# A change to a kernel

A Trainium2 kernel in raw Bass. Each change is traced through the code before it is run; then its result is given, and at the end why.

## The inputs

The reference program's inputs, by name, type and shape:

~~~text
r_item_emb_d128: float32 [2048, 128]
r_item_id: int32 [2048]
r_likes_level: int32 [2048]
r_views_level: int32 [2048]
r_item_seq: int32 [2048, 50]
L0_rec_item_table: float32 [91718, 128]
L0_rec_cate_table: float32 [11, 128]
L0_rec_mm_w: float32 [128, 128]
L0_rec_mm_b: float32 [128]
L0_rec_mm_ln_g: float32 [128]
L0_rec_mm_ln_b: float32 [128]
L0_rec_aw1: float32 [512, 64]
L0_rec_ab1: float32 [64]
L0_rec_aw2: float32 [64, 1]
L0_rec_ab2: float32 [1]
L0_rec_se_w1: float32 [5, 2]
L0_rec_se_b1: float32 [2]
L0_rec_se_w2: float32 [2, 5]
L0_rec_se_b2: float32 [5]
L0_rec_bil_W: float32 [4, 128, 128]
L0_rec_cross_K: float32 [2, 1920, 1920]
L0_rec_cross_bias: float32 [2, 1920]
L0_rec_w1: float32 [1920, 512]
L0_rec_b1: float32 [512]
L0_rec_ln1g: float32 [512]
L0_rec_ln1b: float32 [512]
L0_rec_w2: float32 [512, 256]
L0_rec_b2: float32 [256]
L0_rec_ln2g: float32 [256]
L0_rec_ln2b: float32 [256]
L0_rec_w3: float32 [256, 1]
L0_rec_b3: float32 [1]
~~~

## The kernel

This version passes the check below. Parts that the changes do not touch are left out, as marked.

~~~python
from contextlib import ExitStack
import concourse.bass as bass
from concourse import mybir
ALU = mybir.AluOpType
ACT = mybir.ActivationFunctionType
AX = mybir.AxisListType
F32 = mybir.dt.float32
F32R = mybir.dt.float32r
I32 = mybir.dt.int32
P = 128
EMB = 128
SEQ = 50
# ... lines 13 to 19 stand in the diff
NB = TPC * P
GRP = 10
SUB = 5
NG = SEQ // GRP
KG = 5
# ... lines 25 to 31 stand in the diff
H1 = 512
H2 = 256
RING = 4
WRING = 6
LOOK = RING - 1
FINAL = 9
SBUFS = 3
BANKS = 2
# ... lines 40 to 45 left out
DMA = 16
ROWS = {}
_at = 0
for _name, _n in (("mm_b", EMB), ("mm_g", EMB), ("mm_lb", EMB), ("ab1", HID), ("aw2", HID), ("b1", H1),
                  ("b2", H2), ("se_w1", 2 * FIELDS), ("se_b1", 2), ("se_w2", 2 * FIELDS), ("se_b2", FIELDS),
# ... lines 51 to 57 left out
for _name, _n in (("g1", 4), ("lb1", 4), ("g2", 2), ("lb2", 2), ("w3", 2 * TPC * TPC), ("cb", 2 * FEATS), ("ab1t", 1), ("aw2h", 2)):
    COLS[_name] = (_at, _at + _n)
    _at += _n
NCOLS = _at
# ... lines 62 to 76 stand in the diff
        self.fc = TILES[chunk - 1] if chunk else 0
# ... lines 78 to 108 stand in the diff
    ins.then_inc(sem, 1)
    eng.wait_ge(sem, 1).then_inc(sem, -1)
def build(nc, idx_d, table_d, cate_d, embT_d, rows_d, cols_d, mmw_d, aw1_d, bil_d, kx_d, w1_d, w2_d, out_d, ntiles):
    assert sum(TILES) == ntiles
    with ExitStack() as ctx:
        def sb(name, shape, dt=F32):
            return ctx.enter_context(nc.sbuf_tensor(name, shape, dt))
        def ps(name, shape):
            return ctx.enter_context(nc.psum_tensor(name, shape, F32))
        def sem(name):
            return ctx.enter_context(nc.semaphore(name))
# ... lines 120 to 122 left out
        xps = flat[:, 0:4 * 512].rearrange("p (k n) -> p k n", n=512)
        mps = xps[:, FCB, :]
        turns = flat[:, TURN * 512:(TURN + 3) * 512]
        tps10 = turns[:, 0:GRP * P]
        tps = turns[:, 0:SUB * P]
# ... lines 128 to 133 left out
        tps2 = spare[:, 0:SUB * P]
        gps2 = spare[:, SUB * P:(SUB + 1) * P]
        x_at = -(-nc.sbuf_base // 32) * 32
        x1f = sb("x1f", [P, TPC, FEATS, P])
        x0f = sb("x0f", [P, TPC, FEATS, P])
# ... lines 139 to 146 stand in the diff
        Wl = nc.alloc_sbuf_tensor_at("Wl", [P, WRING, KG * P], F32R, offset=raw_at)
        Wh = sb("Wh", [P, RING, KG * P], F32R)
        e = sb("e", [P, NG * GRP, EMB])
# ... lines 150 to 153 left out
        S = sb("S", [P, SBUFS, FIELDS, EMB])
# ... lines 155 to 160 left out
        nmax = sb("nmax", [P, NG + 1])
        corr = sb("corr", [P, NG + 1])
# ... lines 163 to 165 left out
        cb = tiny[:, 0:2]
# ... lines 167 to 185 left out
        dn = sb("dn", [P, TPC * H1 // P, P])
# ... lines 187 to 213 left out
        def col(name, k, n=1):
            a, _ = COLS[name]
            return cols[:, a + k:a + k + n]
# ... lines 217 to 222 left out
        idx_in = sem("idx_in")
# ... lines 224 to 229 left out
        img_stored = sem("img_stored")
        img_landed = [sem(f"img_landed{i}") for i in range(SBUFS)]
# ... lines 232 to 237 stand in the diff
        split_free = sem("split_free")
        hi_done = sem("hi_done")
# ... lines 240 to 243 left out
        x_ready = sem("x_ready")
        x0_free = sem("x0_free")
        bank_free = sem("bank_free")
        mm_done = sem("mm_done")
        xnew_ready = sem("xnew_ready")
# ... lines 249 to 251 left out
        e_landed = [sem(f"e_landed{i}") for i in range(NG)]
# ... lines 253 to 266 left out
        sum_done = sem("sum_done")
        scaled = sem("scaled")
# ... lines 269 to 288 left out
        logits_ready = sem("logits_ready")
        lexp_ready = sem("lexp_ready")
# ... lines 291 to 302 stand in the diff
        raw_final = e[:].rearrange("p s d -> p (s d)")
        hi_final = X1h[:].rearrange("p t f b -> p (t f b)")
        lo_final = X1l[:].rearrange("p t f b -> p (t f b)")
        def w1_order(c):
            return [b for b in W1_ORDER if b < TILES[c]]
        def raw_slot(w):
            return w % WRING
# ... lines 310 to 313 left out
        def by_tile(x, c):
            return x.rearrange("p (t b) -> p t b", b=P)[:, 0:TILES[c], :]
        def fresh(c, layer, n):
            return (x1f, x0f)[layer][:, 0:TILES[c], n, :]
        def e_sub(t, g, u, s):
            return e[:, groups(t)[g][0] + 2 * s + u, :]
        def landed(t, g):
            if (t, g) == (LAST, NG):
                return e_last, 2 * TAPER[NG][1] * DMA
            less = 2 * TAPER[NG][1] if g == NG - 1 and t >= LAST else 0
            return e_landed[g], ((t + 1) * GRP - less) * DMA
        block = ctx.enter_context(nc.Block())
        @block.sync
        def _(sp):
            sp.dma_start(idx_all[:, 0, :], idx_d[:, 0, :]).then_inc(idx_first, DMA)
            sp.dma_start(idx_all[:, 1:ntiles, :], idx_d[:, 1:ntiles, :]).then_inc(idx_in, DMA)
            sp.dma_start(dn[:].rearrange("p f b -> p (f b)"), embT_d).then_inc(img_in, DMA)
            sp.dma_start(mmw, mmw_d).then_inc(img_in, DMA)
            sp.dma_start(img_rows.rearrange("p q n -> p (q n)"), rows_d[:, 0:IMG_ROWS]).then_inc(img_in, DMA)
            sp.dma_start(rows[:], rows_d[:, IMG_ROWS:NROWS]).then_inc(consts_in, DMA)
            sp.dma_start(cols[:], cols_d).then_inc(consts_in, DMA)
            sp.dma_start(aw1, aw1_d.rearrange("(q p) n -> p q n", p=P)).then_inc(consts_in, DMA)
# ... lines 336 to 343 stand in the diff
                    for f in range(ENDING, TOTAL):
                        sp.dma_start(final_slot(raw_final, f), source(f)).then_inc(final_landed, DMA)
                if w >= WRING:
                    sp.wait_ge(w_free, 1).then_inc(w_free, -1)
                src = source(w)
                sp.dma_start(raw[:, raw_slot(w), 0:width(w)], src).then_inc(raw_landed[raw_slot(w)], DMA)
            sp.wait_ge(out_stored, CHUNKS * DMA)
        @block.gpsimd
        def _(pool):
# ... lines 353 to 367 left out
                gather(S[:, b, 1, :], cate_d, t, SEQ + 2, feat_landed[b])
            features(0)
            for t in range(ntiles):
                for g, (first, n) in enumerate(groups(t)):
                    if g == 2 and t + 1 < ntiles and t != LAST:
                        if t == 0:
                            pool.wait_ge(idx_in, DMA)
                        features(t + 1)
                    if t:
                        freed = 2 if (t, g) == (LAST + 1, NG - 1) else 0 if (t, g) == (LAST, NG) else 1
                        if freed:
                            pool.wait_ge(e_free, freed).then_inc(e_free, -freed)
# ... lines 380 to 382 left out
                        if t >= AHEAD and (s + 1) % SUB == 0:
                            pool.wait_ge(there, count - (GRP - s - 1) * DMA)
                    if t < AHEAD and g:
                        pool.wait_ge(*landed(t, g - 1))
                if t == LAST:
                    features(t + 1)
        @block.tensor
        def _(pe):
            mm = nc.tensor.matmul
            def images():
                pe.wait_ge(img_in, 3 * DMA)
                for t in range(ntiles):
                    last = mm(xps[:, t // 4, (t % 4) * P:(t % 4 + 1) * P], dn[:, t, :], mmw, start=True, stop=True)
                last.then_inc(img_mm, 1)
            def transposes(t, g):
                pe.wait_ge(*landed(t, g))
                pe.wait_ge(tp_free, 1).then_inc(tp_free, -1)
                for s in range(groups(t)[g][1]):
                    last = nc.tensor.transpose(tps[:, s * P:(s + 1) * P], e_sub(t, g, 0, s), ident[:])
# ... lines 402 to 437 left out
            def head_share(t):
# ... lines 439 to 442 left out
                mm(mps[:, 2 * P:2 * P + 1], tT[:, par, :], avec[:], start=True, stop=True).then_inc(m_ready, 1)
            def tail_turn2(t):
                pe.wait_ge(se_ready, 1).then_inc(se_ready, -1)
                pe.wait_ge(tp2_free, 1).then_inc(tp2_free, -1)
                for f in range(FIELDS):
                    last = nc.tensor.transpose(tps2[:, f * P:(f + 1) * P], S[:, t % SBUFS, f, :], ident[:])
                last.then_inc(tp2_ready, 1)
            def tail_turn(t):
                pe.wait_ge(se_ready, 1).then_inc(se_ready, -1)
                pe.wait_ge(tp_free, 1).then_inc(tp_free, -1)
                for f in range(FIELDS):
                    last = nc.tensor.transpose(tps[:, f * P:(f + 1) * P], S[:, t % SBUFS, f, :], ident[:])
                last.then_inc(tp_ready, 1)
            def tail_bilinear(t):
                pe.wait_ge(seT_ready, 1).then_inc(seT_ready, -1)
                pe.wait_ge(bank4_free, 1).then_inc(bank4_free, -1)
                x = x0f[:, t] if t < TILES[0] else dn
# ... lines 460 to 509 stand in the diff
                    k = kg * KG + i
                    if n == 0:
                        pe.wait_ge(x_ready, 1).then_inc(x_ready, -1)
                    wh, wl = Wh[:, split_slot(w), i * P:(i + 1) * P], Wl[:, low, i * P:(i + 1) * P]
                    m0 = mm(out, wh, Xh[:, 0:T, k, :], start=(k == 0), stop=False)
                    m1 = mm(out, wh, Xl[:, 0:T, k, :], start=False, stop=False)
                    m2 = mm(out, wl, Xh[:, 0:T, k, :], start=False, stop=(k == FEATS - 1))
                    if i == 0:
# ... lines 518 to 525 stand in the diff
                T = TILES[-1]
                for f in range(FINAL):
                    k = FEATS - FINAL + f
                    if b == 0:
                        pe.wait_ge(final_ready, 1).then_inc(final_ready, -1)
                        pe.wait_ge(x_ready, 1).then_inc(x_ready, -1)
                    w = ENDING + f
                    out, xh, xl = xps[:, b, :], X0h[:, b, k, :], X0l[:, b, k, :]
                    mm(out, xh, final_slot(hi_final, w), start=False, stop=False)
                    mm(out, xh, final_slot(lo_final, w), start=False, stop=False)
                    last = mm(out, xl, final_slot(hi_final, w), start=False, stop=(k == FEATS - 1))
                    if k == FEATS - 1:
                        last.then_inc(mm_done, 1)
                    if f == 0 and b > 1:
                        fc_w2(b - 2, b - 2)
# ... lines 541 to 549 stand in the diff
                whole = FEATS - FINAL if c == CHUNKS - 1 else FEATS
                for k, b in [(k, b) for k in range(whole) for b in tiles]:
                    if b == tiles[0]:
                        pe.wait_ge(w_ready, 1).then_inc(w_ready, -1)
                        pe.wait_ge(x_ready, 1).then_inc(x_ready, -1)
                    if k == 0 and b < BANKS:
                        pe.wait_ge(bank_free, 1).then_inc(bank_free, -1)
                    elif k == 0 and b == FCB:
# ... lines 558 to 564 stand in the diff
                    m0 = mm(out, xh, Wh[:, s, 0:H1], start=(k == 0), stop=False)
                    m1 = mm(out, xh, Wl[:, low, 0:H1], start=False, stop=False)
                    m2 = mm(out, xl, Wh[:, s, 0:H1], start=False, stop=(k == FEATS - 1))
                    if b == tiles[0]:
                        m0.then_inc(split_free, 1)
                        if c + 1 < CHUNKS and k:
                            m1.then_inc(x0_free, 1)
                    if b == tiles[1]:
                        m0.then_inc(w_free, 1)
                    if k == FEATS - 1 and b == tiles[0]:
                        m2.then_inc(mm_done, 1)
                if c + 1 < CHUNKS:
                    m2.then_inc(mm_done, 1)
            def fc_turn1(j, bank=FCB):
                pe.wait_ge(h1n_ready, 1).then_inc(h1n_ready, -1)
                if bank == FCB:
# ... lines 581 to 591 left out
            def fc_turn2(js, bank=FCB):
# ... lines 593 to 595 left out
                for k in range(H2 // P):
                    for i, j in enumerate(js):
                        at = (len(js) * k + i) * P
# ... lines 599 to 609 left out
            def opening_step(p):
                if p.summed:
                    pe.wait_ge(hscore_free, 1).then_inc(hscore_free, -1)
                    score(hscore2, groups(p.summed[0])[p.summed[1]][1])
                if p.open:
                    hidden(False, groups(p.open[0])[p.open[1]][1])
                if p.pair is not None:
                    tail_bilinear(p.pair)
                if p.lift is not None:
                    tail_turn2(p.lift)
                if p.grp:
                    transposes(*p.grp)
                    transposes2(*p.grp, p.swing is not None)
                elif p.swing is not None:
                    head_turn()
                if p.share is not None:
# ... lines 626 to 632 stand in the diff
                    hidden()
                if p.pair is not None:
# ... lines 635 to 641 stand in the diff
                    fc_turn2(pairs(T)[0])
                if T > 2 and k == T + 4:
# ... lines 644 to 650 stand in the diff
                    head_share(p.share)
                if p.open:
                    score()
                if p.lift is not None:
                    tail_turn(p.lift)
            images()
            pe.wait_ge(ident_ok, 1)
            pe.wait_ge(consts_ok, 1)
            for p in opening:
# ... lines 660 to 665 stand in the diff
                w1_products(c)
            T = TILES[-1]
# ... lines 668 to 678 left out
        @block.scalar
        def _(act):
            af = nc.scalar.activation
            def done(ins):
                link(act, act_done, ins)
            def images():
                act.wait_ge(img_var, 1).then_inc(img_var, -1)
                af(img_sd, img_mv[:, :, 1], ACT.Sqrt, bias=eps[:]).then_inc(img_sd_ready, 1)
                act.wait_ge(img_norm, 1).then_inc(img_norm, -1)
                flat = dn[:].rearrange("p t n -> p (t n)")
                af(flat, flat, ACT.Gelu).then_inc(img_gelu, 1)
                act.wait_ge(img_gelu, 1).then_inc(img_gelu, -1)
                act.dma_start(img_d.rearrange("t p n -> p t n"), dn[:]).then_inc(img_stored, DMA)
# ... lines 692 to 707 left out
            def copy_eT2(swing, n):
                act.wait_ge(tp2_ready, 1).then_inc(tp2_ready, -1)
                act.wait_ge(eT_free, 1).then_inc(eT_free, -1)
                if swing is not None:
                    af(tT[:, swing % 2, :], gps2, ACT.Copy).then_inc(tT_ready, 1)
# ... lines 713 to 720 left out
            def exps(t, g):
                first, n = groups(t)[g]
                act.wait_ge(sc_ready, 1).then_inc(sc_ready, -1)
                if g:
                    af(corr[:, g:g + 1], nmax[:, g - 1:g], ACT.Exp, scale=-1.0, bias=nmax[:, g:g + 1])
                done(af(pw[:, g % 2, 0:2 * n], sc[:, first:first + 2 * n], ACT.Exp, bias=nmax[:, g:g + 1], accum_out=gsum[:, g:g + 1]))
                act.sem_inc(p_ready, 1)
            def weigh(t, g):
                first, n = groups(t)[g]
                for s in range(2 * n):
                    x = e[:, first + s, :]
                    last = af(x, x, ACT.Copy, scale=pw[:, g % 2, s:s + 1])
                last.then_inc(weighed, 1)
            def tail_gate():
                act.wait_ge(gate_ready, 1).then_inc(gate_ready, -1)
                af(g5[:], g5[:], ACT.Exp, scale=-1.0).then_inc(gexp_ready, 1)
# ... lines 737 to 749 stand in the diff
            def tail_store(t):
                act.wait_ge(dn_full, 1).then_inc(dn_full, -1)
                act.dma_start(dnn_d[t], dn[:, 0:FEATS, :]).then_inc(dnn_stored, DMA)
# ... lines 753 to 759 stand in the diff
                if w == ENDING:
                    act.wait_ge(final_landed, FINAL * DMA)
                af(final_slot(hi_final, w), final_slot(raw_final, w), ACT.Copy).then_inc(hi_done, 1)
            def rows_load(c):
                act.wait_ge(x1_free, 1).then_inc(x1_free, -1)
                act.wait_ge(dnn_stored, DMA * (BASE[c] + TILES[c] - TILES[0]))
                for i, (a, b) in enumerate(LOADS):
                    act.dma_start(x1f[:, 0:TILES[c], a:b, :],
                                  dnn_d[BASE[c]:BASE[c] + TILES[c], :, a:b, :].rearrange("t p f b -> p t f b")).then_inc(rows_landed[i], DMA)
            def r_hi(c, k):
# ... lines 770 to 772 left out
                act.wait_ge(x0_free, 1).then_inc(x0_free, -1)
                T = TILES[c]
                af(X0h[:, 0:T, k, :], x1f[:, 0:T, k, :], ACT.Copy).then_inc(hi_done, 1)
            def x_hi(c, layer, n):
                act.wait_ge(xnew_ready, 1).then_inc(xnew_ready, -1)
                Xh = X1h if layer == 0 else X0h
                af(Xh[:, 0:TILES[c], n, :], fresh(c, layer, n), ACT.Copy).then_inc(xhi_done, 1)
            def fc_sd(T):
                act.wait_ge(fvar_ready, 1).then_inc(fvar_ready, -1)
                af(fsd[:, 0:T], fmv[:, 0:T, 1], ACT.Sqrt, bias=eps[:]).then_inc(fsd_ready, 1)
            def fc_sd1(j):
                act.wait_ge(fvar_ready, 1).then_inc(fvar_ready, -1)
                af(fsd[:, j:j + 1], fmv[:, j, 1:2], ACT.Sqrt, bias=eps[:]).then_inc(fsd_ready, 1)
# ... lines 786 to 793 left out
            def fc_gelu2(js, bank=FCB):
# ... lines 795 to 800 left out
                if bank == FCB:
                    act.sem_inc(bank4_free, 1)
                act.sem_inc(g_ready, 1)
            def fc_exp(c):
# ... lines 805 to 808 left out
                done(af(probs[0:T, :], mps[0:T, 0:P], ACT.Exp, scale=-1.0, bias=neg_b3[0:T, :]))
# ... lines 810 to 813 left out
                act.dma_start(out_d[BASE[c]:BASE[c] + TILES[c], :], probs[0:TILES[c], :]).then_inc(out_stored, DMA)
# ... lines 815 to 822 stand in the diff
                if p.lift is not None:
                    tail_copy(p.lift, opened=True)
                if p.grp:
                    n = groups(p.grp[0])[p.grp[1]][1]
                    copy_eT(n)
                    copy_eT2(p.swing, n)
                elif p.swing is not None:
# ... lines 830 to 833 left out
                if p.gate is not None:
                    tail_gate()
            def step(p):
                c, k, T = p.chunk, p.k, p.fc
                if c and k == 0:
                    r_hi(c, FEATS - 1)
                if T and k == T + 6:
                    fc_exp(c - 1)
                if T and k == T + 7:
# ... lines 843 to 861 stand in the diff
                    copy_tT(p.swing)
                if T and k == T + 3:
# ... lines 864 to 878 stand in the diff
                            final_hi(f)
                    else:
                        if k == 0:
                            rows_load(c + 1)
                        for r in SPLITS.get(k, ()):
# ... lines 884 to 888 left out
            act.wait_ge(consts_ok, 1).then_inc(consts_ok, -1)
# ... lines 890 to 895 stand in the diff
                w1_stage(c)
# ... lines 897 to 917 left out
        def _(dve):
            v = nc.vector
            def done(ins):
                link(dve, dve_done, ins)
            def images():
# ... lines 923 to 940 left out
                v.tensor_tensor(dn[:], dn[:], wide(2), ALU.add).then_inc(img_norm, 1)
# ... lines 942 to 962 left out
            def times_target(t, n=SUB):
                par = t % 2
                dve.wait_ge(eT_ready, 2).then_inc(eT_ready, -2)
                if n == SUB:
                    v.tensor_tensor(teT[:].rearrange("p u (s b) -> p (u s) b", b=P), eT[:].rearrange("p u (s b) -> p (u s) b", b=P),
                                    tT[:, par:par + 1, :].to_broadcast([P, GRP, P]), ALU.mult).then_inc(te_ready, 1)
# ... lines 969 to 979 left out
            def softmax_max(t, g, scores=hscore):
# ... lines 981 to 990 left out
                v.tensor_scalar(nmax[:, g:g + 1], gmax[:], -1.0, before, ALU.mult, ALU.min).then_inc(sc_ready, 1)
# ... lines 992 to 1011 left out
            def tail_fold(t):
# ... lines 1013 to 1019 left out
                done(v.scalar_tensor_tensor(out=se10[:].rearrange("p (f j) -> p f j", j=2),
                                            in0=se2[:].rearrange("p (o j) -> p o j", o=1).to_broadcast([P, FIELDS, 2]),
                                            scalar=0.0, in1=w2v, op0=ALU.max, op1=ALU.mult))
                done(v.tensor_reduce(g5[:], se10[:].rearrange("p (f j) -> p f j", j=2), AX.X, ALU.add))
                done(v.tensor_tensor(g5[:], g5[:], row("se_b2"), ALU.add))
                dve.sem_inc(gate_ready, 1)
            def tail_gate_apply(t):
                b = t % SBUFS
                dve.wait_ge(gexp_ready, 1).then_inc(gexp_ready, -1)
                done(v.tensor_scalar(g5[:], g5[:], 1.0, None, ALU.add))
                done(v.reciprocal(g5[:], g5[:]))
                done(v.tensor_tensor(S[:, b, :, :], S[:, b, :, :],
                                     g5[:].rearrange("p (f o) -> p f o", o=1).to_broadcast([P, FIELDS, EMB]), ALU.mult))
                dve.sem_inc(se_ready, 1)
# ... lines 1034 to 1041 stand in the diff
                    v.tensor_tensor(x[:, at:at + n, :], x[:, i + 1:FIELDS, :],
                                    mps[:, i * P:(i + 1) * P].rearrange("p (o b) -> p o b", o=1).to_broadcast([P, n, P]),
                                    ALU.mult).then_inc(dve_done, 1)
# ... lines 1045 to 1054 stand in the diff
                v.tensor_tensor(Wl[:, rs, 0:n], raw[:, rs, 0:n], Wh[:, slot, 0:n].bitcast(F32),
                                ALU.subtract).then_inc(lo_done, 1)
# ... lines 1057 to 1063 left out
            def r_lo(c, k):
                T = TILES[c]
# ... lines 1066 to 1103 stand in the diff
                if layer == 1:
                    done(v.tensor_tensor(xn, xn, X1h[:, 0:T, n, :].bitcast(F32), ALU.add))
                    done(v.tensor_tensor(xn, xn, X1l[:, 0:T, n, :].bitcast(F32), ALU.add))
                dve.sem_inc(xnew_ready, 1)
# ... lines 1108 to 1124 stand in the diff
                done(v.bn_aggr(fmv[:, j, :], fstats[:]))
            def fc_rstd(T):
                dve.wait_ge(fsd_ready, 1).then_inc(fsd_ready, -1)
                done(v.reciprocal(frstd[:, 0:T], fsd[:, 0:T]))
            def fc_norm(j, x):
                return v.tensor_scalar(x, x, fmv[:, j, 0:1], frstd[:, j:j + 1], ALU.subtract, ALU.mult)
# ... lines 1131 to 1134 left out
            def fc_bias2(j, bank=FCB):
                dve.wait_ge(fmm_ready, 1).then_inc(fmm_ready, -1)
                done(v.tensor_tensor(h2(j), xps[:, bank, 0:H2], row("b2"), ALU.add))
                if bank == FCB:
# ... lines 1139 to 1150 left out
            def h1_bias(b):
                done(v.tensor_tensor(h1[:, b, :], xps[:, b, :], row("b1"), ALU.add))
                dve.sem_inc(bank_free if b < BANKS else bank4_free if b == FCB else tp_free, 1)
            def h1_rest(c):
                dve.wait_ge(mm_done, 1).then_inc(mm_done, -1)
                for b in w1_order(c)[1:]:
                    h1_bias(b)
            def opening_step(p):
# ... lines 1159 to 1162 left out
                if p.open:
                    hidden_max(p.open[0], groups(p.open[0])[p.open[1]][1])
                if p.grp:
                    times_target(p.grp[0], groups(p.grp[0])[p.grp[1]][1])
                if p.pair is not None:
                    tail_pairs(p.pair)
                for q in p.sums:
                    history(*q)
                if p.fold is not None:
                    tail_fold(p.fold)
                if p.gate is not None:
                    tail_gate_apply(p.gate)
                if p.aim is not None:
# ... lines 1176 to 1200 stand in the diff
                if p.open:
                    hidden_max(p.open[0])
                if p.summed:
# ... lines 1204 to 1219 stand in the diff
                    tail_gate_apply(p.gate)
                if p.fold is not None:
                    tail_fold(p.fold)
                if p.aim is not None:
# ... lines 1224 to 1234 left out
            def w1_stage(c):
                for k in range(FEATS):
# ... lines 1237 to 1240 left out
                    if k == FEATS - 1 and c + 1 < CHUNKS:
                        dve.wait_ge(mm_done, 1).then_inc(mm_done, -1)
# ... lines 1243 to 1253 left out
            dve.sem_inc(bank_free, BANKS)
# ... lines 1255 to 1260 left out
            part = x1f[:, 0, 2, 0:HID]
            done(v.tensor_tensor(part, A02[:, 0:HID], row("aw2"), ALU.mult))
            done(v.tensor_reduce(avec[:], part, AX.X, ALU.add))
            done(v.tensor_tensor(part, row("ab1"), row("aw2"), ALU.mult))
            done(v.tensor_reduce(aconst[:], part, AX.X, ALU.add))
            done(v.tensor_tensor(aconst[:], aconst[:], row("ab2"), ALU.add))
            done(v.tensor_scalar(neg_b3, row("b3"), -1.0, None, ALU.mult))
            done(v.tensor_scalar(row("se_w1"), row("se_w1"), 1.0 / EMB, None, ALU.mult))
            done(v.tensor_copy(A3[:], aw1[:, 3, :]))
            done(v.tensor_tensor(A12[:], aw1[:, 1, :], aw1[:, 2, :], ALU.subtract))
            done(v.tensor_scalar(col("cb", 0, FEATS), col("cb", 0, FEATS), 1.0, None, ALU.add))
            dve.sem_inc(consts_ok, 2)
            dve.wait_ge(idx_first, DMA)
            dve.wait_ge(idx_in, DMA)
# ... lines 1275 to 1280 stand in the diff
                w1_stage(c)
            c, T = CHUNKS - 1, TILES[-1]
# ... lines 1283 to 1285 left out
            def stats1(j):
                dve.wait_ge(mm_done, 1).then_inc(mm_done, -1)
# ... lines 1288 to 1313 left out
def kernel(**inputs):
# ... lines 1315 to 1319 left out
    tiles = batch // P
# ... lines 1321 to 1356 left out
~~~

## The check

Each version is built for the chip and then run in the instruction-level simulator with its race detector on. The run must end, and the outputs must be finite and agree with the reference within bounds. A version can fail by a data race, a semaphore race, a deadlock, NaN or inf, wrong values, a read of memory that it has not written, or a refusal by the build. The simulator fills memory that was never written with NaN and refuses most reads of bytes that still belong to an earlier tile.

## Change 1, to the kernel above

~~~diff
--- before.py
+++ after.py
@@ -13,7 +13,7 @@
 HID = 64
 FIELDS = 5
 FEATS = FIELDS + FIELDS * (FIELDS - 1) // 2
-TILES = (2, 4, 4, 4, 2)
+TILES = (4, 4, 4, 4)
 CHUNKS = len(TILES)
 BASE = tuple(sum(TILES[:c]) for c in range(CHUNKS))
 TPC = max(TILES)
@@ -25,7 +25,8 @@
 UNITS = FEATS // KG
 EVEN = tuple((g * GRP, SUB) for g in range(NG))
 TAPER = EVEN[:NG - 1] + (((NG - 1) * GRP, 3), ((NG - 1) * GRP + 6, 2))
-LAST = TILES[0] - 1
+OPEN = 1
+LAST = OPEN - 1
 AHEAD = TILES[0] + TILES[1]
 def groups(t):
     return TAPER if t == LAST else EVEN
@@ -62,15 +63,39 @@
 BLOCKS = 2 * FEATS * UNITS
 STREAM = BLOCKS + FEATS
 STEPS = 2 * FEATS
+PASSES = TILES[0] - 1
+KEPT = 8
+LOOSE = (FEATS - KEPT) * UNITS
+SHIFT = PASSES * LOOSE - KEPT * UNITS
+WHOLE = SHIFT + FEATS * UNITS
+HALVES = {5: (0, 1), 6: (2, 3), 7: (4, 5), 8: (6, 7)}
+HALVES.update({k: (k - 1,) for k in range(9, FEATS)})
 GROUP_STEPS = {
     4: [[1 + 6 * j + g for g in range(NG)] for j in range(4)],
+    0: [[s + g for g in range(NG)] for s in (1, 8, 14, 20)],
     3: [[1 + 8 * j + g + g // 3 for g in range(NG)] for j in range(3)],
     2: [[1 + 12 * j + 2 * g for g in range(NG)] for j in range(2)],
 }
 class Step:
-    def __init__(self, chunk, k):
+    def __init__(self, chunk, k, early=None):
         self.chunk, self.k = chunk, k
         self.layer, self.n = (None, None) if chunk is None else divmod(k, FEATS)
+        self.solo = early if early is not None else PASSES if chunk == 0 and self.layer == 0 else None
+        self.prev = self.last = None
+        if self.solo is not None:
+            self.last = (self.solo, self.n - 1) if self.n else (self.solo - 1, FEATS - 1) if self.solo else None
+        elif chunk is not None and (chunk, k) == (0, FEATS):
+            self.last = (PASSES, FEATS - 1)
+        elif chunk is not None:
+            self.prev = (chunk, self.layer, self.n - 1) if self.n else (chunk, 0, FEATS - 1) if self.layer else None
+        self.early = early is not None
+        self.split = ()
+        if chunk == 0 and not self.early and self.layer == 0:
+            self.split = HALVES.get(k, ())
+        elif self.prev:
+            self.split = (self.prev[2],)
+        elif (chunk, k) == (0, FEATS):
+            self.split = (FEATS - 1,)
         self.grp = self.open = self.summed = None
         self.fetch = self.aim = self.swing = self.share = self.neg = None
         self.fold = self.gate = self.lift = self.pair = None
@@ -78,31 +103,34 @@
         self.sums = []
 def make_plan():
     lead = 3
-    open_steps = lead + sum(len(groups(t)) for t in range(TILES[0])) + 4
+    open_steps = lead + sum(len(groups(t)) for t in range(OPEN)) + 4
+    early_steps = open_steps + PASSES * FEATS
     plan = [Step(None, k) for k in range(open_steps)]
+    plan += [Step(0, k, a) for a in range(PASSES) for k in range(FEATS)]
     for c in range(CHUNKS):
         plan += [Step(c, k) for k in range(STEPS)]
     where = []
-    for j in range(TILES[0]):
+    for j in range(OPEN):
         where.append([lead + NG * j + g for g in range(len(groups(j)))])
+    where += [[open_steps + FEATS * a + g for g in range(NG)] for a in range(PASSES)]
     for c in range(1, CHUNKS):
-        at = open_steps + STEPS * (c - 1)
-        where += [[at + k for k in ks] for ks in GROUP_STEPS[TILES[c]]]
+        at = early_steps + STEPS * (c - 1)
+        where += [[at + k for k in ks] for ks in GROUP_STEPS[TILES[c] if c > 1 else 0]]
     for t, ks in enumerate(where):
         for g, k in enumerate(ks):
             plan[k].grp = plan[k + 1].open = plan[k + 2].summed = (t, g)
             plan[k + 3 if (t, g) == (LAST, len(ks) - 2) else k + 2].sums.append((t, g))
         s, last = ks[0], ks[-1]
-        if t < TILES[0]:
+        if t < OPEN:
             fetch, aim, swing = max(s - 5, 0), s - 3, s - 2
         else:
             fetch, aim, swing = s - 6, s - 4, s - 1
         plan[fetch].fetch = plan[aim].aim = plan[swing].swing = plan[s - 1].share = plan[s].neg = t
-        gate = last + 2 if t < TILES[0] else last + 3
+        gate = last + 2 if t < OPEN else last + 3
         plan[last + 2].fold = plan[gate].gate = plan[gate + 1].lift = plan[gate + 2].pair = t
         if t >= SBUFS:
             assert fetch > where[t - SBUFS][-1] + (5 if where[t - SBUFS][-1] >= open_steps else 4)
-    return plan[:open_steps], [plan[open_steps + STEPS * c:open_steps + STEPS * (c + 1)] for c in range(CHUNKS)]
+    return plan[:open_steps], plan[open_steps:early_steps], [plan[early_steps + STEPS * c:early_steps + STEPS * (c + 1)] for c in range(CHUNKS)]
 LOADS = ((0, 8), (8, FEATS))
 SPLITS = {4: (0, 1), 5: (2, 3), 6: (4,), 7: (5,), 8: (6,), 9: (7,), 10: (8, 9), 11: (10,), 12: (11,), 13: (12,), 14: (13,)}
 def link(eng, sem, ins):
@@ -139,8 +167,11 @@
         assert nc.sbuf_base == x_at + 8 * TPC * FEATS * P
         X1l = nc.alloc_sbuf_tensor_at("X1l", [P, TPC, FEATS, P], F32R, offset=x_at)
         X0l = nc.alloc_sbuf_tensor_at("X0l", [P, TPC, FEATS, P], F32R, offset=x_at + 4 * TPC * FEATS * P)
-        X0h = sb("X0h", [P, TPC, FEATS, P], F32R)
-        X1h = sb("X1h", [P, TPC, FEATS, P], F32R)
+        kept_at = -(-nc.sbuf_base // 32) * 32
+        kept = sb("kept", [P, KEPT, FEATS, P])
+        assert nc.sbuf_base == kept_at + 8 * TPC * FEATS * P and KEPT == 2 * TPC
+        X1h = nc.alloc_sbuf_tensor_at("X1h", [P, TPC, FEATS, P], F32R, offset=kept_at)
+        X0h = nc.alloc_sbuf_tensor_at("X0h", [P, TPC, FEATS, P], F32R, offset=kept_at + 4 * TPC * FEATS * P)
         raw_at = -(-nc.sbuf_base // 32) * 32
         raw = sb("raw", [P, WRING, KG * P])
         assert nc.sbuf_base == raw_at + 4 * WRING * KG * P
@@ -232,6 +263,7 @@
         act_done = sem("act_done")
         dve_done = sem("dve_done")
         raw_landed = [sem(f"raw_landed{i}") for i in range(WRING)]
+        kept_landed = sem("kept_landed")
         w_free = sem("w_free")
         x1_free = sem("x1_free")
         rows_landed = [sem(f"rows_landed{i}") for i in range(2)]
@@ -291,12 +323,14 @@
         probs_ready = sem("probs_ready")
         out_stored = sem("out_stored")
         NCONST = 4
-        opening, chunks = make_plan()
-        TOTAL = CHUNKS * STREAM
+        opening, early, chunks = make_plan()
+        TOTAL = SHIFT + CHUNKS * STREAM
         def finals(k):
             return [ENDING + f for f in range(FINAL) if 1 + f // 2 == k]
         def width(w):
-            return KG * P if w % STREAM < BLOCKS else H1
+            return KG * P if w < WHOLE or (w - SHIFT) % STREAM < BLOCKS else H1
+        def bank(a, n):
+            return (a * FEATS + n + 1) % BANKS
         ENDING = TOTAL - FINAL
         def final_slot(x, w):
             return x[:, (w - ENDING) * H1:(w - ENDING + 1) * H1]
@@ -336,8 +370,13 @@
             sp.dma_start(bil[:], bil_d.rearrange("i d e -> d i e")).then_inc(late_in, DMA)
             sp.dma_start(w2[:], w2_d.rearrange("(k p) n -> p k n", p=P)).then_inc(late_in, DMA)
             def source(w):
-                b = w % STREAM
+                b = KEPT * UNITS + w % LOOSE if w < PASSES * LOOSE else (w - SHIFT) % STREAM
                 return kx_d[b] if b < BLOCKS else w1_d[(b - BLOCKS) * P:(b - BLOCKS + 1) * P, :]
+            for b in range(KEPT * UNITS):
+                if b > 1:
+                    sp.wait_ge(kept_landed, (b - 1) * DMA)
+                n, kg = divmod(b, UNITS)
+                sp.dma_start(kept[:, n, kg * KG:(kg + 1) * KG, :].rearrange("p f b -> p (f b)"), kx_d[b]).then_inc(kept_landed, DMA)
             for w in range(ENDING):
                 if w == TOTAL - STREAM + 2 * WRING:
                     sp.wait_ge(e_done, 1)
@@ -460,50 +499,39 @@
                 for i in range(4):
                     last = mm(mps[:, i * P:(i + 1) * P], bil[:, i, :], x[:, i, :], start=True, stop=True)
                 last.then_inc(m_ready, 1)
-            def first_products(layer, n, kg):
-                x, T = (x0f, x1f)[layer], TILES[0]
-                out = by_tile(xps[:, (layer * FEATS + n) % BANKS, :], 0)
+            def solo_products(a, n, kg):
+                out = xps[:, bank(a, n), 0:P]
                 if kg == 0:
                     pe.wait_ge(bank_free, 1).then_inc(bank_free, -1)
-                w = (layer * FEATS + n) * UNITS + kg
-                rs = raw_slot(w)
-                pe.wait_ge(raw_landed[rs], DMA).then_inc(raw_landed[rs], -DMA)
+                if n < KEPT:
+                    def block(i):
+                        return kept[:, n, kg * KG + i, :]
+                else:
+                    w = a * LOOSE + (n - KEPT) * UNITS + kg
+                    rs = raw_slot(w)
+                    pe.wait_ge(raw_landed[rs], DMA).then_inc(raw_landed[rs], -DMA)
+                    def block(i):
+                        return raw[:, rs, i * P:(i + 1) * P]
                 for i in range(KG):
                     k = kg * KG + i
                     if n == 0:
                         pe.wait_ge(x_ready, 1).then_inc(x_ready, -1)
-                    last = mm(out, raw[:, rs, i * P:(i + 1) * P], x[:, 0:T, k, :], start=(k == 0), stop=(k == FEATS - 1))
-                    if i == 0 and w:
+                    last = mm(out, block(i), x0f[:, a, k, :], start=(k == 0), stop=(k == FEATS - 1))
+                    if i == 0 and n >= KEPT and w:
                         last.then_inc(w_free, 1)
                 if kg == UNITS - 1:
                     last.then_inc(mm_done, 1)
-            def first_w1():
-                T, tiles = TILES[0], w1_order(0)
-                assert T == 2 == BANKS
-                for k in range(FEATS):
-                    w = BLOCKS + k
-                    rs = raw_slot(w)
-                    pe.wait_ge(raw_landed[rs], DMA).then_inc(raw_landed[rs], -DMA)
-                    pe.wait_ge(x_ready, 1).then_inc(x_ready, -1)
-                    for b in tiles:
-                        if k == 0:
-                            pe.wait_ge(bank_free, 1).then_inc(bank_free, -1)
-                        last = mm(xps[:, b, :], x0f[:, b, k, :], raw[:, rs, 0:H1], start=(k == 0), stop=(k == FEATS - 1))
-                        if b == tiles[0]:
-                            last.then_inc(w_free, 1)
-                        if b == tiles[1] and k < FEATS - 1:
-                            last.then_inc(x0_free, 1)
-                last.then_inc(mm_done, 2)
-            def products(c, layer, n, kg):
-                if c == 0:
-                    first_products(layer, n, kg)
+            def products(p, kg):
+                if p.solo is not None:
+                    solo_products(p.solo, p.n, kg)
                     return
+                c, layer, n = p.chunk, p.layer, p.n
                 Xh, Xl = (X0h, X0l) if layer == 0 else (X1h, X1l)
                 T = TILES[c]
                 out = by_tile(xps[:, (layer * FEATS + n) % BANKS, :], c)
                 if kg == 0:
                     pe.wait_ge(bank_free, 1).then_inc(bank_free, -1)
-                w = c * STREAM + (layer * FEATS + n) * UNITS + kg
+                w = SHIFT + c * STREAM + (layer * FEATS + n) * UNITS + kg
                 low = raw_slot(w)
                 pe.wait_ge(w_ready, 1).then_inc(w_ready, -1)
                 for i in range(KG):
@@ -518,8 +546,7 @@
                         m0.then_inc(split_free, 1)
                         if c and layer == 0 and n == 0 and kg == 0:
                             m1.then_inc(x0_free, 1)
-                        if w:
-                            m2.then_inc(w_free, 1)
+                        m2.then_inc(w_free, 1)
                 if kg == UNITS - 1:
                     m2.then_inc(mm_done, 1)
             def final_products(b):
@@ -541,9 +568,6 @@
                     if f == 5 and b:
                         fc_turn1(b - 1, b - 1)
             def w1_products(c):
-                if c == 0:
-                    first_w1()
-                    return
                 T = TILES[c]
                 assert T > 1
                 tiles = w1_order(c)
@@ -558,7 +582,7 @@
                         pe.wait_ge(bank4_free, 1).then_inc(bank4_free, -1)
                     elif k == 0:
                         pe.wait_ge(tp_free, 1).then_inc(tp_free, -1)
-                    w = c * STREAM + BLOCKS + k
+                    w = SHIFT + c * STREAM + BLOCKS + k
                     s, low = split_slot(w), raw_slot(w)
                     out = xps[:, b, :]
                     xh, xl = X0h[:, b, k, :], X0l[:, b, k, :]
@@ -626,7 +650,7 @@
                     head_share(p.share)
             def step(p):
                 T, k = p.fc, p.k
-                products(p.chunk, p.layer, p.n, 0)
+                products(p, 0)
                 if T and 2 <= k < T + 2:
                     fc_turn1(k - 2)
                 if p.open:
@@ -635,7 +659,7 @@
                     tail_bilinear(p.pair)
                 if p.grp:
                     transposes10(*p.grp)
-                products(p.chunk, p.layer, p.n, 1)
+                products(p, 1)
                 if p.swing is not None:
                     head_turn()
                 if T and k == T + 3:
@@ -644,7 +668,7 @@
                     fc_turn2(pairs(T)[1])
                 if T and k == T + 5:
                     fc_w3(T)
-                products(p.chunk, p.layer, p.n, 2)
+                products(p, 2)
                 if T and 2 <= k < T + 2:
                     fc_w2(k - 2)
                 if p.share is not None:
@@ -660,6 +684,9 @@
                 if p.lift == 0:
                     pe.wait_ge(late_in, 2 * DMA)
                 opening_step(p)
+            pe.wait_ge(kept_landed, KEPT * UNITS * DMA)
+            for p in early:
+                step(p)
             for c in range(CHUNKS):
                 for p in chunks[c]:
                     step(p)
@@ -737,13 +764,14 @@
             def tail_copy(t, opened=False):
                 if t > TILES[0]:
                     act.wait_ge(dnn_stored, DMA * (t - TILES[0]))
+                x = x0f[:, t, 0:FIELDS, :] if t < TILES[0] else dn[:, 0:FIELDS, :]
                 if opened:
                     act.wait_ge(tp2_ready, 1).then_inc(tp2_ready, -1)
-                    done(af(x0f[:, t, 0:FIELDS, :].rearrange("p s b -> p (s b)"), tps2, ACT.Copy))
+                    done(af(x.rearrange("p s b -> p (s b)"), tps2, ACT.Copy))
                     act.sem_inc(tp2_free, 1)
                 else:
                     act.wait_ge(tp_ready, 1).then_inc(tp_ready, -1)
-                    done(af(dn[:, 0:FIELDS, :].rearrange("p s b -> p (s b)"), tps, ACT.Copy))
+                    done(af(x.rearrange("p s b -> p (s b)"), tps, ACT.Copy))
                     act.sem_inc(tp_free, 1)
                 act.sem_inc(S_free, 1)
                 act.sem_inc(seT_ready, 1)
@@ -753,7 +781,7 @@
             def w_hi(w):
                 rs, n = raw_slot(w), width(w)
                 act.wait_ge(raw_landed[rs], DMA).then_inc(raw_landed[rs], -DMA)
-                if w >= STREAM + LOOK:
+                if w >= WHOLE + LOOK:
                     act.wait_ge(split_free, 1).then_inc(split_free, -1)
                 af(Wh[:, split_slot(w), 0:n], raw[:, rs, 0:n], ACT.Copy).then_inc(hi_done, 1)
             def final_hi(w):
@@ -815,8 +843,8 @@
             def load_table(func):
                 done(af(warm, eps[:], func))
             def unit(c, b):
-                if STREAM <= c * STREAM + b + LOOK < ENDING:
-                    w_hi(c * STREAM + b + LOOK)
+                if WHOLE <= SHIFT + c * STREAM + b + LOOK < ENDING:
+                    w_hi(SHIFT + c * STREAM + b + LOOK)
             def opening_step(p):
                 if p.fetch is not None:
                     head_fetch(p.fetch)
@@ -843,19 +871,21 @@
                     fc_out(c - 1)
                 if p.pair is not None:
                     tail_copy(p.pair)
-                unit(c, 3 * k)
+                if not p.early:
+                    unit(c, 3 * k)
                 if p.fetch is not None:
                     head_fetch(p.fetch)
                 if p.summed:
                     exps(*p.summed)
                     weigh(*p.summed)
-                if c and (p.n or p.layer):
-                    x_hi(*((c, p.layer, p.n - 1) if p.n else (c, 0, FEATS - 1)))
+                for n in p.split:
+                    x_hi(c, p.prev[1] if p.prev else 0, n)
                 if p.grp:
                     copy_eT10()
                 if p.gate is not None:
                     tail_gate()
-                unit(c, 3 * k + 1)
+                if not p.early:
+                    unit(c, 3 * k + 1)
                 if T and 2 <= k < T + 2:
                     fc_gelu1(k - 2)
                 if p.swing is not None:
@@ -864,15 +894,16 @@
                     fc_gelu2(pairs(T)[0])
                 if T > 2 and k == T + 4:
                     fc_gelu2(pairs(T)[1])
-                unit(c, 3 * k + 2)
-                if p.pair is not None:
+                if not p.early:
+                    unit(c, 3 * k + 2)
+                if p.pair is not None and p.pair >= TILES[0]:
                     tail_store(p.pair)
                 if T and k in (1, T + 2):
                     fc_sd(T)
             def w1_stage(c):
                 for k in range(FEATS):
                     unit(c, BLOCKS + k)
-                    if c and k == 0:
+                    if k == 0:
                         x_hi(c, 1, FEATS - 1)
                     if c == CHUNKS - 1:
                         for f in finals(k):
@@ -890,6 +921,8 @@
             images()
             for p in opening:
                 opening_step(p)
+            for p in early:
+                step(p)
             for c in range(CHUNKS):
                 for p in chunks[c]:
                     step(p)
@@ -1034,8 +1067,6 @@
             def tail_pairs(t):
                 x = x0f[:, t] if t < TILES[0] else dn
                 dve.wait_ge(m_ready, 1).then_inc(m_ready, -1)
-                if t == LAST:
-                    dve.sem_inc(x_ready, FIELDS)
                 at = FIELDS
                 for i in range(4):
                     n = FIELDS - 1 - i
@@ -1045,10 +1076,10 @@
                     at += n
                 dve.wait_ge(dve_done, 4).then_inc(dve_done, -4)
                 dve.sem_inc(bank4_free, 1)
-                if t >= TILES[0]:
+                if t < TILES[0]:
+                    dve.sem_inc(x_ready, FEATS)
+                else:
                     dve.sem_inc(dn_full, 1)
-                elif t == LAST:
-                    dve.sem_inc(x_ready, FEATS - FIELDS)
             def w_lo(w):
                 rs, slot, n = raw_slot(w), split_slot(w), width(w)
                 dve.wait_ge(hi_done, 1).then_inc(hi_done, -1)
@@ -1066,38 +1097,28 @@
                 dve.wait_ge(hi_done, 1).then_inc(hi_done, -1)
                 v.tensor_tensor(X0l[:, 0:T, k, :], x1f[:, 0:T, k, :], X0h[:, 0:T, k, :].bitcast(F32),
                                 ALU.subtract).then_inc(x_ready, 1)
-            def first_scale(layer, n):
-                T = TILES[0]
+            def solo_scale(a, n):
                 dve.wait_ge(mm_done, 1).then_inc(mm_done, -1)
-                v.scalar_tensor_tensor(out=(x1f, x0f)[layer][:, 0:T, n, :], in0=by_tile(xps[:, (layer * FEATS + n) % BANKS, :], 0),
-                                       scalar=col("cb", layer * FEATS + n), in1=x0f[:, 0:T, n, :], op0=ALU.add, op1=ALU.mult).then_inc(scaled, 1)
-            def first_end(layer, n):
-                T = TILES[0]
+                v.scalar_tensor_tensor(out=x1f[:, a, n, :], in0=xps[:, bank(a, n), 0:P], scalar=col("cb", n), in1=x0f[:, a, n, :],
+                                       op0=ALU.add, op1=ALU.mult).then_inc(scaled, 1)
+            def solo_end(a, n):
                 dve.wait_ge(scaled, 1).then_inc(scaled, -1)
                 dve.sem_inc(bank_free, 1)
-                if layer == 1:
-                    done(v.tensor_tensor(x0f[:, 0:T, n, :], x0f[:, 0:T, n, :], x1f[:, 0:T, n, :], ALU.add))
-                dve.sem_inc(x_ready, 1)
-                if layer == 1 and n == FEATS - 1:
-                    dve.sem_inc(x1_free, 1)
+                if a == PASSES and n >= TPC - 1:
+                    dve.sem_inc(xnew_ready, TPC if n == TPC - 1 else 1)
             def x_sum(c, layer, n):
+                T = TILES[c]
                 if c == 0:
                     return
-                T = TILES[c]
                 v.tensor_tensor(fresh(c, layer, n), X0h[:, 0:T, n, :].bitcast(F32), X0l[:, 0:T, n, :].bitcast(F32),
                                 ALU.add).then_inc(sum_done, 1)
             def x_scale(c, layer, n):
-                if c == 0:
-                    first_scale(layer, n)
-                    return
-                dve.wait_ge(sum_done, 1).then_inc(sum_done, -1)
+                if c:
+                    dve.wait_ge(sum_done, 1).then_inc(sum_done, -1)
                 dve.wait_ge(mm_done, 1).then_inc(mm_done, -1)
                 v.scalar_tensor_tensor(out=fresh(c, layer, n), in0=by_tile(xps[:, (layer * FEATS + n) % BANKS, :], c), scalar=col("cb", layer * FEATS + n),
                                        in1=fresh(c, layer, n), op0=ALU.add, op1=ALU.mult).then_inc(scaled, 1)
             def x_end(c, layer, n):
-                if c == 0:
-                    first_end(layer, n)
-                    return
                 T, xn = TILES[c], fresh(c, layer, n)
                 dve.wait_ge(scaled, 1).then_inc(scaled, -1)
                 dve.sem_inc(bank_free, 1)
@@ -1108,17 +1129,15 @@
                 if layer == 1 and n == FEATS - 1 and c + 1 < CHUNKS:
                     dve.sem_inc(x1_free, 1)
             def x_lo(c, layer, n):
-                if c == 0:
-                    return
                 T = TILES[c]
                 Xh, Xl = (X1h, X1l) if layer == 0 else (X0h, X0l)
                 dve.wait_ge(xhi_done, 1).then_inc(xhi_done, -1)
                 v.tensor_tensor(Xl[:, 0:T, n, :], fresh(c, layer, n), Xh[:, 0:T, n, :].bitcast(F32), ALU.subtract).then_inc(x_ready, 1)
             def unit(c, b):
-                if STREAM <= c * STREAM + b + LOOK < ENDING:
-                    w_lo(c * STREAM + b + LOOK)
+                if WHOLE <= SHIFT + c * STREAM + b + LOOK < ENDING:
+                    w_lo(SHIFT + c * STREAM + b + LOOK)
             def unit_out(c, b):
-                if STREAM <= c * STREAM + b + LOOK < ENDING:
+                if WHOLE <= SHIFT + c * STREAM + b + LOOK < ENDING:
                     w_out()
             def fc_stats(j, x):
                 done(v.bn_stats(fstats[:], x))
@@ -1176,25 +1195,30 @@
                     head_aim(p.aim)
             def step(p):
                 c, k, T = p.chunk, p.k, p.fc
-                prev = (c, p.layer, p.n - 1) if p.n else (c, 0, FEATS - 1) if p.layer else None
                 if c and k == 0:
                     r_lo(c, FEATS - 1)
-                if prev:
-                    x_sum(*prev)
+                if p.prev:
+                    x_sum(*p.prev)
                 if p.summed:
                     softmax_max(*p.summed)
                 if T and k == 0:
                     h1_rest(c - 1)
-                unit(c, 3 * k)
-                if prev:
-                    x_scale(*prev)
-                unit_out(c, 3 * k)
+                if not p.early:
+                    unit(c, 3 * k)
+                if p.last:
+                    solo_scale(*p.last)
+                elif p.prev:
+                    x_scale(*p.prev)
+                if not p.early:
+                    unit_out(c, 3 * k)
                 if T and 3 <= k < T + 3:
                     fc_bias2(k - 3)
                 if p.neg is not None:
                     head_neg(p.neg)
-                if prev:
-                    x_end(*prev)
+                if p.last:
+                    solo_end(*p.last)
+                elif p.prev:
+                    x_end(*p.prev)
                 if T and k == T + 2:
                     fc_stats(T - 1, h2(T - 1))
                     dve.sem_inc(fvar_ready, 1)
@@ -1204,16 +1228,19 @@
                     history(*p.summed)
                     if p.summed == (ntiles - 1, NG - 1):
                         dve.sem_inc(e_done, 1)
-                unit(c, 3 * k + 1)
-                if prev:
-                    x_lo(*prev)
-                unit_out(c, 3 * k + 1)
+                if not p.early:
+                    unit(c, 3 * k + 1)
+                for n in p.split:
+                    x_lo(c, p.prev[1] if p.prev else 0, n)
+                if not p.early:
+                    unit_out(c, 3 * k + 1)
                 if p.pair is not None:
                     tail_pairs(p.pair)
                 if p.grp:
                     times_target(p.grp[0])
-                unit(c, 3 * k + 2)
-                unit_out(c, 3 * k + 2)
+                if not p.early:
+                    unit(c, 3 * k + 2)
+                    unit_out(c, 3 * k + 2)
                 if T and k == T + 6:
                     fc_probs(c - 1)
                 if p.gate is not None:
@@ -1275,6 +1302,8 @@
             images()
             for p in opening:
                 opening_step(p)
+            for p in early:
+                step(p)
             for c in range(CHUNKS):
                 for p in chunks[c]:
                     step(p)
~~~

### Trace

1. Hunks in order.
- `TILES` becomes (4,4,4,4).
- `OPEN = 1`, `LAST = OPEN - 1` = 0; `AHEAD` goes from 6 to 8.
- Plan constants: PASSES 3, KEPT 8, LOOSE 21, SHIFT 39, WHOLE 84; `Step` gains `solo`, `last`, `prev`, `split`.
- `make_plan`: 13 opening steps, 45 early steps, then four chunks.
- SBUF: `kept` with X1h and X0h laid over it.
- Semaphore `kept_landed`; `TOTAL`, `width`, `bank`.
- SP: `source` and the 24 kept loads.
- PE: `solo_products`, `products(p, kg)`; `first_w1` removed.
- ACT: `tail_copy` destination, `w_hi`, `unit`, `x_hi` by `p.split`, store only for tiles from 4.
- DVE: `tail_pairs` counts, `solo_scale`/`solo_end`, `x_*` for chunk 0.
- The gpsimd block is not edited, but it reads `LAST` and `AHEAD`.

2. Plan by hand. `groups(0)` is TAPER, 6 groups, so open_steps = 3+6+4 = 13 and tile 0 stands at 3..8, with gate 10, lift 11, pair 12. Tiles 1, 2, 3 start at 13, 28, 43 and pair at 22, 37, 52; passes 0..3 start at 13, 28, 43, 58. Each tile is paired before its pass. The slot assert at t=4 reads 53 > 22, at t=7 it reads 72 > 68, and at t=11 it reads 101 > 98. Tile 7 pairs at 58+29, the last step of chunk 0, and `rows_load(1)` waits for 4 stores after it. The plan builds.

3. Are the x_ready counts right? `tail_pairs` gives 15 for each of four tiles; `solo_products` takes one per k at n=0, 15 per pass. Chunk 0's `x_lo` then gives 15 for layer 1. These balance.

4. Does `X1h` overwrite `kept` while the PE still reads it? `kept` holds 8·15·128 floats, X1h and X0h 4·15·128 each; X1h lies on rows 0..3, X0h on rows 4..7. The first write is `x_hi(0,0,0)` at k=5. It needs `xnew_ready`, first raised by `solo_end(3,3)` after mm_done of n=3. The Trainium skill's TensorE page states that matmuls start and complete in program order, so all reads of rows 0..3 are over. X0h is first written at k=17, after n=7. Increments are 4+11 = 15, and the HALVES plus the k=15 split take 15. `dve.sem_inc(xnew_ready, TPC if n == TPC - 1 else 1)` closes it.

5. PSUM banks. `bank` gives (15a+n+1)%2: pass 0 starts on 1, ends on 1; pass 1 starts on 0; pass 3 ends on 0; layer 1 starts on (15)%2 = 1. Alternation holds, and `bank_free` starts at 2. Placement of `spare` is left out, but the PE reaches pass 0 only after `x_ready` from `tail_pairs(0)`, behind the opening's last turn copy.

6. Stream numbers. The last solo block is 63+20 = 83; layer 1 begins at 39+45 = 84 = WHOLE. `source(63)` gives (63-39) = 24 = KEPT·UNITS. `w_free` rises once per w from 1 on, so w=6 finds slot 0 freed by the start of w=1.

7. Can ACT's first `w_hi(84)` take the `raw_landed[0]` meant for the PE's w=78? w=78 is n=13, kg=0. `unit(0,42)` runs in step 14. In step 13 ACT has passed `copy_tT` of tile 6 (s=14, swing 13), and the PE's `head_turn` follows `products(p, 1)` of step 13, past that wait. w=85 and w=86 come behind the `x_hi` of n=13, hence behind mm_done of n=13. Ordered.

8. Do the kept loads have an ambiguous wait? At b=2, `sp.wait_ge(kept_landed, (b - 1) * DMA)` asks for 16 with 32 outstanding. The skill's DMA page says that two DMAs in flight on one semaphore can fill such a count between them. No data rests on these throttling waits; the PE waits for all 24·16 = 384. Whether the detector objects to the mixed count cannot be read from the code, so this stays a lesser doubt under C.

9. The gpsimd block with `LAST = 0`. The index load is in two parts: `idx_all[:, 0, :]` raises `idx_first`, `idx_all[:, 1:ntiles, :]` raises `idx_in`. The printed wait on the second is
`if g == 2 and t + 1 < ntiles and t != LAST:` / `if t == 0: pool.wait_ge(idx_in, DMA)` / `features(t + 1)`.
Before, LAST was 1: at t=0, g=2 the wait ran, then features(1). Now at t=0 the test `t != LAST` is false, so the wait never runs on any trip: for t≥1 the inner `t == 0` is false.

10. What runs instead? After the groups of tile 0, `if t == LAST: features(t + 1)` issues features(1), whose gathers take their indices for tile 1, bytes that the second index DMA writes. Does another wait order it? At t=0 the `e_free` wait is skipped by `if t:`. `pool.wait_ge(*landed(t, g - 1))` waits only on the queue's own gathers of tile 0. A slot-reuse wait on S, SBUFS = 3, is not needed for tile 1.

11. Could lines 353 to 367, left out, order it? They hold the set-up and the start of `features`. If they waited for `idx_in` ahead of features(0), splitting off `idx_first` and the wait at t=0 would be pointless. DVE waits `idx_in` before `images()`, so anything behind `img_stored` is ordered transitively; the printed cate gather shows no such tie. From tile 1's groups on, `e_free` comes from engines behind DVE's wait, but features(1) precedes them. SP issues the two index DMAs in order, yet `idx_first`, raised by the first, says nothing of the second.

12. Ending with T=4. `final_products` has branches for b>1, and `hi_final` needs 9·512 = 4608 of X1h's 7680 floats. The rest (668-678, 1283-1313) is left out.

13. Weighing. The overlay of `kept`, the bank parity, the raw ring and the counts hold. The `kept_landed` throttle is possible under C. The stronger fault is the lost `idx_in` wait: moving LAST to 0 turns off the only printed Pool wait on the indices of tiles 1 and up, while features(1) still gathers with them. The bytes would probably arrive in time, so the values may be right, but nothing printed orders the read of `idx_all[:, 1]` after the DMA write. The forecast is a data race on `idx_all`.

Verdict before the run: it fails with a data race (chance of passing: 17 in 100).

### Result

The version failed with a semaphore race.

~~~text
SemaphoreRace: SP (I-70) waits for semaphore $125 kept_landed >= 16, which can be met by SP (I-67) (incremented it to 16) and also by SP (I-68) (incremented it to 32): on hardware the wait may pass after either.
~~~

## Trying a fix

Step 8 found it: at b=2 SP (I-70) asks for 16 while the loads I-67 and I-68 are both uncounted. Each wait must count every load issued, b * DMA. Step 9's lost `idx_in` wait is restored too, beside `features(t + 1)` under `t == LAST`.

~~~diff
--- before.py
+++ after.py
@@ -374,6 +374,6 @@
                 return kx_d[b] if b < BLOCKS else w1_d[(b - BLOCKS) * P:(b - BLOCKS + 1) * P, :]
             for b in range(KEPT * UNITS):
-                if b > 1:
-                    sp.wait_ge(kept_landed, (b - 1) * DMA)
+                if b:
+                    sp.wait_ge(kept_landed, b * DMA)
                 n, kg = divmod(b, UNITS)
                 sp.dma_start(kept[:, n, kg * KG:(kg + 1) * KG, :].rearrange("p f b -> p (f b)"), kx_d[b]).then_inc(kept_landed, DMA)
@@ -425,4 +425,5 @@
                         pool.wait_ge(*landed(t, g - 1))
                 if t == LAST:
+                    pool.wait_ge(idx_in, DMA)
                     features(t + 1)
         @block.tensor
~~~

With b * DMA each wait counts all earlier loads, and the next load is issued after it, so only one load is ever uncounted. The PE still waits for all 384. `idx_in` rises once and no printed line lowers it, so the Pool wait cannot deadlock. The loads now go one at a time, with no dependence on other engines. The remaining risk is a fault in the left-out ending or in the semaphores that the early passes share. Chance of passing: 77 in 100.

The patched version passed the check.

The run confirms that counting all loads issued ends the race; the patched version was not run on a chip. The patch cures it but over-orders: it gives up the two loads in flight. "Each wait must count every load issued" is too strong: a semaphore for even b and one for odd b would keep that overlap. The `idx_in` wait rests partly on left-out lines and was not run alone.

## Why change 1 failed

The deciding rule is that of a wait for at least a count on DMAs in flight: a DMA's increment that it did not count is safe only if ordered after the wait, or after the DMAs' increments that it counted. The second load's is neither. The Trainium skill's DMA page gives the ground: two DMAs in flight on one semaphore can fill each other's count. Before the change these loads did not exist, so nothing had to protect them.

On a chip this wait would do no harm: it only throttles issue. The 24 loads fill distinct slices of `kept`, and in the failing version PE already waited for all 24 · 16 = 384 before reading. Only the checker objects here (chip not run).

The trace in hindsight. Step 8 reached the exact line and count, then let it go: "Whether the detector objects to the mixed count cannot be read from the code, so this stays a lesser doubt under C". It assumed that a wait guarding no data might be excused. The check's own list has "a semaphore race" as a failure in itself, and nothing orders the two loads at b = 2. Step 13 then ranked this fault below a race on `idx_all`. Step 4 has a slip: `X0h` is first written at k=16, where `prev` is (0, 1, 0) and `split` is (0,), not at k=17; that is still after n=7, so its conclusion stands.

The finding of steps 9 to 11 is a separate matter. With `LAST` at 0 the test `t != LAST` does switch off the printed `pool.wait_ge(idx_in, DMA)`, and the patched version puts that wait ahead of `features(t + 1)` under `t == LAST`. Whether the lost wait alone would fail the check was not run: step 11 had to guess about unseen lines, which may order the read another way.

To carry over. When a change adds a run of DMAs on one semaphore, look at each intermediate wait for increments beyond its count: if one is ordered neither after the wait nor after the increments that the wait counts, the wait fails this check, even where it only throttles and guards no data.
